# A change to a kernel

A Trainium2 kernel in Tile for eight cores. Each change is traced through the code before it is run; then its result is given, and at the end why.

## The kernel

This version passes the check below. Lines that stand in the diff are not repeated here, as marked.

~~~python
import concourse.bass as bass
import concourse.tile as tile
from concourse import mybir
from concourse.masks import make_identity
FP32 = mybir.dt.float32
BF16 = mybir.dt.bfloat16
# ... lines 7 to 14 stand in the diff
    ALLC = [list(range(8))]
    NT = 4
# ... lines 17 to 24 stand in the diff
    ):
        nc.scalar.preload_act_table_set("natural_log_exp_and_others")
        x_sb = cp.tile([128, NT, 128], BF16, name="x_sb")
        xv = ins["L0_attn_x"][:, :, :].rearrange("b p h -> p b h")
        nc.sync.dma_start(out=x_sb[:, 0, :], in_=xv[:, 0, :])
        w1_sb = cp.tile([128, NE, 512], BF16, name="w1_sb")
        w1p = cp.tile([128, NE, 512], BF16, name="w1p")
        w2_sb = cp.tile([128, NE, 4, 128], BF16, name="w2_sb")
        b2_sb = cp.tile([8, 128], BF16, name="b2_sb")
        g_sb = cp.tile([8, 128], BF16, name="g_sb")
        w1v = ins["L0_ffn_w1"][:, :, :].rearrange("e h f -> h e f")
        w2v = ins["L0_ffn_w2"][:, :, :].rearrange("e (p c) h -> p e c h", c=4)
        nc.sync.dma_start(out=w1_sb[:, 0:2, :], in_=w1v[:, 0:2, :])
        nc.scalar.dma_start(out=g_sb[:], in_=ins["L0_ffn_gate_w"][:, :])
# ... lines 39 to 54 stand in the diff
        nc.gpsimd.affine_select(
            out=T[:], in_=ident[:], pattern=[[0, 128]], compare_op=ALU.is_gt,
            fill=-1.0, base=127, channel_multiplier=-1,
        )
        nc.gpsimd.memset(T[:, 127:128], 0.0)
        cst = {}
        for i, v in enumerate((1e-5, 1e-3, -1.0)):
            cst[v] = cp.tile([128, 1], FP32, name="cst%d" % i)
            nc.gpsimd.memset(cst[v][:], v)
        neg1 = cst[-1.0]
# ... lines 65 to 71 stand in the diff
        nc.gpsimd.memset(e127[:], 0.0)
        nc.gpsimd.memset(e127[:, 127:128], 1.0)
        make_xnT("at")
        ones_row = cp.tile([1, 128], BF16, name="ones_row")
        nc.gpsimd.memset(ones_row[:], 1.0)
        make_xnT("f2")
        C = cp.tile([128, 128], BF16, name="C")
        nc.gpsimd.tensor_scalar(
            out=C[:], in0=ident[:], scalar1=-1.0 / 128, scalar2=None, op0=ALU.add
        )
        bmask = cp.tile([128, 16, 8], BF16, name="bmask")
        nc.gpsimd.memset(bmask[:], 1.0)
        nc.gpsimd.affine_select(
            out=bmask[:], in_=bmask[:], pattern=[[-8, 16], [0, 8]],
            compare_op=ALU.is_ge, fill=0.0, base=0, channel_multiplier=1,
        )
        nc.gpsimd.affine_select(
            out=bmask[:], in_=bmask[:], pattern=[[8, 16], [0, 8]],
            compare_op=ALU.is_ge, fill=0.0, base=7, channel_multiplier=-1,
        )
        dsel = cp.tile([128, 8], BF16, name="dsel")
        dself = cp.tile([128, 8], FP32, name="dself")
        nc.vector.reduce_sum(
            dself[:], ident[:].rearrange("p (h d) -> p d h", d=8), axis=AX.X
        )
        nc.gpsimd.tensor_copy(dsel[:], dself[:])
# ... lines 98 to 345 stand in the diff
~~~

## The check

Each version is built for the chip and then run in the instruction-level simulator with its race detector on. The run must end, and the outputs must be finite and agree with the reference within bounds. A version can fail by a data race, a semaphore race, a deadlock, NaN or inf, wrong values, a read of memory that it has not written, or a refusal by the build. The simulator fills memory that was never written with NaN and refuses most reads of bytes that still belong to an earlier tile. Tile gives a tile its slot at its first write; tiles of one tag take their slots in the order in which the code first writes them, while other ready work may be reordered; a deadlock over slots is found when the kernel is built.

## Change 1, to the kernel above

~~~diff
--- before.py
+++ after.py
@@ -7,8 +7,64 @@
 ALU = mybir.AluOpType
 ACTF = mybir.ActivationFunctionType
 AX = mybir.AxisListType
+ET = mybir.EngineType
 def input_shard_spec():
     return {"L0_attn_x": (None, ("core_a", "core_b", "hbm"), None)}
+class Op:
+    def __init__(self, eng, us, fn, deps, prio, alloc=None, last=None, ready=0.0):
+        self.eng = eng if isinstance(eng, dict) else {eng: us}
+        self.fn, self.deps, self.prio = fn, deps, prio
+        self.alloc = alloc
+        self.last = last
+        self.ready = ready
+        self.end = None
+        self.held = None
+LAT = {"P": 0.20, "A": 0.17, "D": 0.15, "G": 0.17}
+def list_schedule(ops, slots):
+    free = {e: 0.0 for e in "PADG"}
+    slots = {k: [0.0] * n for k, n in slots.items()}
+    users = {}
+    for o in ops:
+        o.users = 0
+    readers = {}
+    for o in ops:
+        for x in o.last or ():
+            readers[id(x)] = o
+    todo = list(ops)
+    order = []
+    while todo:
+        best = None
+        for o in todo:
+            t = o.ready
+            ok = True
+            for d, extra in o.deps:
+                if d.end is None:
+                    ok = False
+                    break
+                t = max(t, d.end + extra)
+            if not ok:
+                continue
+            if o.alloc is not None:
+                if not slots[o.alloc]:
+                    continue
+                t = max(t, min(slots[o.alloc]))
+            for e, us in o.eng.items():
+                st = max(t, free[e])
+                key = (st, o.prio, st + us)
+                if best is None or key < best[0]:
+                    best = (key, o, e, us)
+        assert best is not None, "no op can start"
+        (st, _, _), o, e, us = best
+        todo.remove(o)
+        o.end = st + us + LAT[e]
+        free[e] = st + us
+        if o.alloc is not None:
+            slots[o.alloc].remove(min(slots[o.alloc]))
+        for x in o.last or ():
+            slots[x.alloc].append(st + us + LAT[e])
+        order.append((st, len(order), o, e))
+    order.sort(key=lambda r: r[:2])
+    return [(o, e) for _, _, o, e in order]
 def kernel(tc, ins, outs):
     nc = tc.nc
     out = outs[0]
@@ -17,8 +73,8 @@
     NE = 8
     with (
         tc.sbuf_pool(name="const", bufs=1) as cp,
-        tc.sbuf_pool(name="work", bufs=3) as wp,
-        tc.sbuf_pool(name="hid", bufs=5) as hp,
+        tc.sbuf_pool(name="work", bufs=6) as wp,
+        tc.sbuf_pool(name="hid", bufs=24) as hp,
         tc.psum_pool(name="ph", bufs=3) as ph,
         tc.psum_pool(name="po", bufs=2) as po,
         tc.psum_pool(name="pt", bufs=3) as pt,
@@ -39,16 +95,22 @@
         nc.scalar.dma_start(
             out=w1p[127:128, :, :], in_=ins["L0_ffn_b1"][:, :].unsqueeze(0)
         )
+        nc.scalar.dma_start(out=b2_sb[:], in_=ins["L0_ffn_b2"][:, :])
         nc.sync.dma_start(out=x_sb[:, 1:4, :], in_=xv[:, 1:4, :])
         nc.sync.dma_start(out=w2_sb[:, 0:2, :, :], in_=w2v[:, 0:2, :, :])
-        for s in (slice(2, 4), slice(4, 8)):
+        for s in (slice(2, 4), slice(4, 6), slice(6, 8)):
             nc.sync.dma_start(out=w1_sb[:, s, :], in_=w1v[:, s, :])
             nc.sync.dma_start(out=w2_sb[:, s, :, :], in_=w2v[:, s, :, :])
-        nc.sync.dma_start(out=b2_sb[:], in_=ins["L0_ffn_b2"][:, :])
         wa = {}
         for n in ("Wq", "Wq2", "Wk", "Wk2", "Wv", "Wv2", "Wo"):
             wa[n] = cp.tile([128, 128], BF16, name="a_" + n)
             nc.sync.dma_start(out=wa[n][:], in_=ins["L0_attn_" + n][:, :])
+        bcs = {}
+        for n in ("gamma", "beta"):
+            bcs[n] = cp.tile([128, 128], BF16, name="bc_" + n)
+            nc.sync.dma_start(
+                out=bcs[n][:], in_=ins["L0_attn_" + n][:].partition_broadcast(128)
+            )
         ident = cp.tile([128, 128], BF16, name="ident")
         make_identity(nc, ident[:])
         T = cp.tile([128, 128], BF16, name="T")
@@ -65,7 +127,7 @@
         xnTs = {}
         def make_xnT(phase):
             t = cp.tile([128, NT, 128], BF16, name="xnT_" + phase)
-            nc.gpsimd.memset(t[96:128, :, :], 1.0)
+            nc.vector.memset(t[96:128, :, :], 1.0)
             xnTs[phase] = t
         make_xnT("f1")
         e127 = cp.tile([1, 128], BF16, name="e127")
@@ -98,248 +160,358 @@
         rows = cp.tile([1, 7, 128], BF16, name="rows")
         for i, n in enumerate(("bq", "bk", "bv", "bq2", "bk2", "bv2", "bo")):
             nc.gpsimd.dma_start(out=rows[:, i, :], in_=ins["L0_attn_" + n][:].unsqueeze(0))
-        bcs = {}
-        for n in ("gamma", "beta"):
-            bcs[n] = cp.tile([128, 128], BF16, name="bc_" + n)
-            nc.gpsimd.dma_start(
-                out=bcs[n][:], in_=ins["L0_attn_" + n][:].partition_broadcast(128)
-            )
-        def norm_T(src, t, phase, eng):
-            st = wp.tile([128, 6], FP32, name="st")
-            mv = wp.tile([128, 2], FP32, name="mv")
-            rs = wp.tile([128, 1], FP32, name="rs")
-            nc.vector.bn_stats(out=st[:], in_=src[:, t, :])
-            nc.vector.bn_aggr(out=mv[:], in_=st[:])
-            nc.scalar.activation(rs[:], mv[:, 1:2], ACTF.Ln, bias=cst[1e-5][:])
-            nc.scalar.activation(rs[:], rs[:], ACTF.Exp, scale=-0.5)
-            xn = wp.tile([128, 128], BF16, name="xn")
-            eng.tensor_scalar(
-                out=xn[:], in0=src[:, t, :], scalar1=mv[:, 0:1], scalar2=rs[:],
-                op0=ALU.subtract, op1=ALU.mult,
-            )
-            pT = pt.tile([128, 128], BF16, name="pT", tag="t")
-            nc.tensor.transpose(pT[:], xn[:], ident[:])
-            nc.scalar.copy(xnTs[phase][:127, t, :], pT[:127, :])
-        gw = {}
-        def gate(phase, t):
-            lg = pt.tile([128, 8], FP32, name="lg", tag="t")
-            nc.tensor.matmul(lg[:], lhsT=xnTs[phase][:, t, :], rhs=gT[:], start=True, stop=True)
-            nm = wp.tile([128, 1], FP32, name="nm")
-            nc.vector.tensor_reduce(out=nm[:], in_=lg[:], op=ALU.min, axis=AX.X)
-            ex = wp.tile([128, 8], FP32, name="ex")
-            zs = wp.tile([128, 1], FP32, name="zs")
-            nc.scalar.activation(ex[:], lg[:], ACTF.Exp, bias=nm[:], scale=-1.0, accum_out=zs[:])
-            mx = wp.tile([128, 8], FP32, name="mx")
-            nc.vector.max(out=mx[:], in_=ex[:])
-            rz = wp.tile([128, 1], FP32, name="rz")
-            nc.vector.reciprocal(rz[:], zs[:])
-            msk = wp.tile([128, 8], FP32, name="msk")
-            nc.vector.scalar_tensor_tensor(
-                out=msk[:], in0=ex[:], scalar=mx[:, 1:2], in1=ex[:], op0=ALU.is_ge, op1=ALU.mult
-            )
-            wg = wp.tile([128, 8], FP32, name="wg_%s%d" % (phase, t), bufs=1)
-            nc.vector.tensor_scalar(out=wg[:], in0=msk[:], scalar1=rz[:], scalar2=0.5, op0=ALU.mult, op1=ALU.mult)
-            wgb = wp.tile([128, 8], BF16, name="wgb_%s%d" % (phase, t), bufs=1)
-            nc.gpsimd.tensor_copy(wgb[:], wg[:])
-            gw[phase, t] = (wg, wgb)
-        def b2_base(phase, t, src):
-            wgb = gw[phase, t][1]
-            pw = pt.tile([8, 128], BF16, name="pwT", tag="t")
-            nc.tensor.transpose(pw[:], wgb[:], ident[:])
-            wgT = wp.tile([8, 128], BF16, name="wgT")
-            nc.scalar.copy(wgT[:], pw[:])
-            pb = pt.tile([128, 128], FP32, name="pb", tag="t")
-            nc.tensor.matmul(pb[:], lhsT=wgT[:], rhs=b2_sb[:], start=True, stop=True)
-            base = wp.tile([128, 128], FP32, name="base")
-            nc.vector.tensor_tensor(out=base[:], in0=pb[:], in1=src[:, t, :], op=ALU.add)
-            gw[phase, t] = (gw[phase, t][0], base)
-        ev_ctr = [0]
-        hts = {}
-        def evict_relu(dst, src):
-            k = ev_ctr[0]
-            ev_ctr[0] += 1
-            if k % 8 == 7:
-                nc.vector.tensor_scalar_max(dst, src, 0.0)
+        ops = []
+        lane = {"A": nc.scalar, "D": nc.vector, "G": nc.gpsimd}
+        def op(eng, us, fn, deps=(), prio=0.0, alloc=None, last=None, ready=0.0):
+            deps = [d if isinstance(d, tuple) else (d, 0.0) for d in deps if d is not None]
+            o = Op(eng, us, fn, deps, prio, alloc, last, ready)
+            ops.append(o)
+            return o
+        def copy(e, dst, src):
+            if e == "A":
+                nc.scalar.copy(dst, src)
             else:
-                nc.scalar.activation(dst, src, ACTF.Relu)
-        def up(phase, t, e):
-            p = ph.tile([128, 4, 128], FP32, name="p_h")
-            for c in range(4):
-                nc.tensor.matmul(p[:, c, :], lhsT=w1p[:, e, c::4], rhs=xnTs[phase][:, t, :], start=True, stop=True)
-            hT = hp.tile([128, 4, 128], BF16, name="hT")
-            evict_relu(hT[:], p[:])
-            hts[phase, t, e] = hT
-        def down(phase, t, e, acc, dst=None):
-            hT = hts.pop((phase, t, e))
-            p = po.tile([128, 128], FP32, name="p_o")
-            for c in range(4):
-                nc.tensor.matmul(p[:], lhsT=hT[:, c, :], rhs=w2_sb[:, e, c, :], start=(c == 0), stop=(c == 3))
-            wg, base = gw[phase, t]
-            nc.vector.scalar_tensor_tensor(
-                out=(acc[:, t, :] if (e < NE - 1 or dst is None) else dst),
-                in0=p[:], scalar=wg[:, e : e + 1],
-                in1=(base[:] if e == 0 else acc[:, t, :]), op0=ALU.mult, op1=ALU.add,
-            )
+                lane[e].tensor_copy(dst, src)
+        EV = {"A": 0.158, "D": 0.198}
+        B = {}
+        def sb(key, shape, dt, name, bufs=None):
+            kw = {} if bufs is None else {"bufs": bufs}
+            B[key] = wp.tile(shape, dt, name=name, **kw)
+            return B[key]
+        def ps(key, pool, shape, dt, name, tag):
+            B[key] = pool.tile(shape, dt, name=name, tag=tag)
+            return B[key]
+        def norm(src, t, phase, deps, prio, ready=0.0):
+            K = (phase, t)
+            def f_stats(e):
+                nc.vector.bn_stats(out=sb(("st", K), [128, 6], FP32, "st")[:], in_=src[:, t, :])
+            def f_aggr(e):
+                nc.vector.bn_aggr(out=sb(("mv", K), [128, 2], FP32, "mv")[:], in_=B["st", K][:])
+            def f_ln(e):
+                nc.scalar.activation(sb(("rs", K), [128, 1], FP32, "rs")[:], B["mv", K][:, 1:2], ACTF.Ln, bias=cst[1e-5][:])
+            def f_exp(e):
+                nc.scalar.activation(B["rs", K][:], B["rs", K][:], ACTF.Exp, scale=-0.5)
+            def f_xn(e):
+                nc.vector.tensor_scalar(
+                    out=sb(("xn", K), [128, 128], BF16, "xn")[:], in0=src[:, t, :],
+                    scalar1=B["mv", K][:, 0:1], scalar2=B["rs", K][:], op0=ALU.subtract, op1=ALU.mult,
+                )
+            def f_T(e):
+                nc.tensor.transpose(ps(("pT", K), pt, [128, 128], BF16, "pT", "t")[:], B["xn", K][:], ident[:])
+            def f_copy(e):
+                copy(e, xnTs[phase][:127, t, :], B["pT", K][:127, :])
+            a = op("D", 0.202, f_stats, deps, prio, ready=ready)
+            b = op("D", 0.075, f_aggr, [a], prio)
+            c = op("A", 0.188, f_ln, [b], prio)
+            d = op("A", 0.094, f_exp, [c], prio)
+            x = op("D", 0.256, f_xn, [d], prio)
+            p = op("P", 0.066, f_T, [x], prio, alloc="t")
+            return op(EV, 0, f_copy, [p], prio, last=[p])
+        def gate(phase, t, dep, prio):
+            K = ("g" + phase, t)
+            def f_lg(e):
+                lg = ps(("lg", K), pt, [128, 8], FP32, "lg", "t")
+                nc.tensor.matmul(lg[:], lhsT=xnTs[phase][:, t, :], rhs=gT[:], start=True, stop=True)
+            def f_nm(e):
+                nc.vector.tensor_reduce(out=sb(("nm", K), [128, 1], FP32, "nm")[:], in_=B["lg", K][:], op=ALU.min, axis=AX.X)
+            def f_ex(e):
+                ex = sb(("ex", K), [128, 8], FP32, "ex")
+                zs = sb(("zs", K), [128, 1], FP32, "zs")
+                nc.scalar.activation(ex[:], B["lg", K][:], ACTF.Exp, bias=B["nm", K][:], scale=-1.0, accum_out=zs[:])
+            def f_mx(e):
+                nc.vector.max(out=sb(("mx", K), [128, 8], FP32, "mx")[:], in_=B["ex", K][:])
+            def f_rz(e):
+                nc.vector.reciprocal(sb(("rz", K), [128, 1], FP32, "rz")[:], B["zs", K][:])
+            def f_msk(e):
+                nc.vector.scalar_tensor_tensor(
+                    out=sb(("msk", K), [128, 8], FP32, "msk")[:], in0=B["ex", K][:], scalar=B["mx", K][:, 1:2],
+                    in1=B["ex", K][:], op0=ALU.is_ge, op1=ALU.mult,
+                )
+            def f_wg(e):
+                wg = sb(("wg", phase, t), [128, 8], FP32, "wg_%s%d" % (phase, t), bufs=1)
+                nc.vector.tensor_scalar(out=wg[:], in0=B["msk", K][:], scalar1=B["rz", K][:], scalar2=0.5, op0=ALU.mult, op1=ALU.mult)
+            def f_wgb(e):
+                lane[e].tensor_copy(sb(("wgb", K), [128, 8], BF16, "wgb")[:], B["wg", phase, t][:])
+            def f_pw(e):
+                nc.tensor.transpose(ps(("pw", K), pt, [8, 128], BF16, "pwT", "t")[:], B["wgb", K][:], ident[:])
+            def f_wgT(e):
+                copy(e, sb(("wgT", K), [8, 128], BF16, "wgT")[:], B["pw", K][:])
+            a = op("P", 0.025, f_lg, [dep, gT_ready], prio, alloc="t")
+            b = op("D", 0.073, f_nm, [a], prio)
+            c = op("A", 0.244, f_ex, [b], prio, last=[a])
+            d = op("D", 0.077, f_mx, [c], prio)
+            r = op("D", 0.075, f_rz, [c], prio)
+            m = op("D", 0.138, f_msk, [d], prio)
+            w = op("D", 0.133, f_wg, [m, r], prio)
+            v = op({"D": 0.07, "G": 0.13}, 0, f_wgb, [w], prio + 2)
+            p = op("P", 0.03, f_pw, [v], prio + 2, alloc="t")
+            q = op(EV, 0, f_wgT, [p], prio + 2, last=[p])
+            return w, q
+        def ffn(phase, t, src, acc, dst, xn_op, wg_ops, u0, src_op, w_ready):
+            w_op, wgT_op = wg_ops
+            K = (phase, t)
+            def f_pb(e):
+                pb = ps(("pb", K), pt, [128, 128], FP32, "pb", "t")
+                nc.tensor.matmul(pb[:], lhsT=B["wgT", ("g" + phase, t)][:], rhs=b2_sb[:], start=True, stop=True)
+            def f_b2(e):
+                nc.vector.tensor_tensor(out=acc[:, t, :], in0=B["pb", K][:], in1=acc[:, t, :], op=ALU.add)
+            stt = None
+            for ex in range(NE):
+                u = u0 + ex
+                KE = (phase, t, ex)
+                def f_up(e, ex=ex, KE=KE):
+                    p = ps(("h", KE), ph, [128, 4, 128], FP32, "p_h", "p_h")
+                    for c in range(4):
+                        nc.tensor.matmul(p[:, c, :], lhsT=w1p[:, ex, c::4], rhs=xnTs[phase][:, t, :], start=True, stop=True)
+                def f_relu(e, KE=KE):
+                    hT = hp.tile([128, 4, 128], BF16, name="hT")
+                    B["hT", KE] = hT
+                    if e == "A":
+                        nc.scalar.activation(hT[:], B["h", KE][:], ACTF.Relu)
+                    else:
+                        nc.vector.tensor_scalar_max(hT[:], B["h", KE][:], 0.0)
+                def f_down(e, ex=ex, KE=KE):
+                    p = ps(("o", KE), po, [128, 128], FP32, "p_o", "p_o")
+                    hT = B["hT", KE]
+                    for c in range(4):
+                        nc.tensor.matmul(p[:], lhsT=hT[:, c, :], rhs=w2_sb[:, ex, c, :], start=(c == 0), stop=(c == 3))
+                def f_stt(e, ex=ex, KE=KE):
+                    nc.vector.scalar_tensor_tensor(
+                        out=(dst if (dst is not None and ex == NE - 1) else acc[:, t, :]),
+                        in0=B["o", KE][:], scalar=B["wg", phase, t][:, ex : ex + 1],
+                        in1=(src if ex == 0 else acc)[:, t, :], op0=ALU.mult, op1=ALU.add,
+                    )
+                r1, r2 = w_ready[ex]
+                a = op("P", 0.263, f_up, [xn_op, w1_ops[ex]], u, alloc="h")
+                b = op({"A": 0.478, "D": 0.598}, 0, f_relu, [a], u, last=[a])
+                c = op("P", 0.263, f_down, [b], u - 1, alloc="o", ready=r2)
+                stt = op("D", 0.263, f_stt, [c, stt, w_op, src_op], u - 1, last=[c])
+                if ex == 4:
+                    p = op("P", 0.066, f_pb, [wgT_op], u, alloc="t")
+                    stt = op("D", 0.202, f_b2, [p, stt], u, last=[p])
+            return stt
+        T0 = 8.5
+        xr = [11.2 - T0] + [13.0 - T0] * 3
+        w_ready = [(12.5, 14.0)] * 2 + [(14.9, 15.7)] * 2 + [(16.5, 17.3)] * 2 + [(18.1, 18.9)] * 2
+        w_ready = [(r1 - T0, r2 - T0) for r1, r2 in w_ready]
+        gT = cp.tile([128, 8], BF16, name="gT")
+        gT0 = cp.tile([128, 8], BF16, name="gT0")
+        def f_pg(e):
+            nc.tensor.transpose(ps("pg", pt, [128, 8], BF16, "pg", "t")[:], g_sb[:], ident[:8, :8])
+        def f_gT0(e):
+            nc.vector.tensor_copy(gT0[:], B["pg"][:])
+        def f_pg2(e):
+            nc.tensor.matmul(ps("pg2", pt, [128, 8], FP32, "pg2", "t")[:], lhsT=T[:], rhs=gT0[:], start=True, stop=True)
+        def f_gT(e):
+            nc.vector.tensor_scalar(out=gT[:], in0=B["pg2"][:], scalar1=-1.0, scalar2=None, op0=ALU.mult)
+        a = op("P", 0.03, f_pg, [], -50, alloc="t", ready=11.6 - T0)
+        b = op("D", 0.07, f_gT0, [a], -50, last=[a])
+        c = op("P", 0.03, f_pg2, [b], -50, alloc="t", ready=12.1 - T0)
+        gT_ready = op("D", 0.07, f_gT, [c], -50, last=[c])
+        w1_ops = []
+        for ex in range(NE):
+            def f_prep(e, ex=ex):
+                pw = ps(("pw1", ex), ph, [128, 512], FP32, "pw1", "p_h")
+                nc.tensor.matmul(pw[:], lhsT=T[:], rhs=w1_sb[:, ex, :], start=True, stop=True)
+            def f_prep2(e, ex=ex):
+                copy(e, w1p[:127, ex, :], B["pw1", ex][:127, :])
+            a = op("P", 0.263, f_prep, [], ex - 2.5, alloc="h", ready=w_ready[ex][0])
+            w1_ops.append(op({"A": 0.478, "D": 0.598}, 0, f_prep2, [a], ex - 2.5, last=[a]))
+        wf = cp.tile([128, 3, 128], BF16, name="wf")
+        Woc = cp.tile([128, 2, 128], BF16, name="Woc")
+        R = cp.tile([128, 2, 128], BF16, name="R")
+        aw_r = 20.0 - T0
+        wf_ops = []
+        for i, n in enumerate(("q", "k", "v")):
+            def f1(e, i=i, n=n):
+                pw = ps(("wt", i), pt, [128, 128], FP32, "pwt", "t")
+                nc.tensor.matmul(pw[:], lhsT=wa["W" + n][:], rhs=T[:], start=True, stop=False)
+                nc.tensor.matmul(pw[:], lhsT=rows[:, i, :], rhs=e127[:], start=False, stop=True)
+            def f2(e, i=i, n=n):
+                copy(e, sb(("wT", i), [128, 128], BF16, "wT")[:], B["wt", i][:])
+            def f3(e, i=i, n=n):
+                pw2 = ps(("w2", i), pt, [128, 128], FP32, "pw2", "t")
+                nc.tensor.matmul(pw2[:], lhsT=B["wT", i][:], rhs=wa["W" + n + "2"][:], start=True, stop=False)
+                nc.tensor.matmul(pw2[:], lhsT=e127[:], rhs=rows[:, 3 + i, :], start=False, stop=(i == 2))
+                if i < 2:
+                    nc.tensor.matmul(pw2[:], lhsT=e127[:], rhs=ones_row[:], start=False, stop=True)
+            def f4(e, i=i, n=n):
+                copy(e, wf[:, i, :], B["w2", i][:])
+            pr = 6 + i
+            a = op("P", 0.13, f1, [], pr, alloc="t", ready=aw_r + 0.3 * i)
+            b = op(EV, 0, f2, [a], pr, last=[a])
+            c = op("P", 0.2, f3, [b], pr, alloc="t")
+            wf_ops.append(op(EV, 0, f4, [c], pr, last=[c]))
+        def f_o1(e):
+            nc.tensor.transpose(ps("pwo", pt, [128, 128], BF16, "pwo", "t")[:], wa["Wo"][:], ident[:])
+        def f_o2(e):
+            copy(e, sb("woT", [128, 128], BF16, "woT", bufs=1)[:], B["pwo"][:])
+        def f_r1(e):
+            pw = ps("prt", pt, [128, 128], FP32, "pwt", "t")
+            nc.tensor.matmul(pw[:], lhsT=ident[:], rhs=T[:], start=True, stop=False)
+            nc.tensor.matmul(pw[:], lhsT=rows[:, 6, :], rhs=e127[:], start=False, stop=True)
+        def f_r2(e):
+            copy(e, sb("RT", [128, 128], BF16, "RT", bufs=1)[:], B["prt"][:])
+        a = op("P", 0.066, f_o1, [], 12, alloc="t", ready=aw_r + 1.2)
+        woT_op = op(EV, 0, f_o2, [a], 12, last=[a])
+        a = op("P", 0.13, f_r1, [], 12, alloc="t", ready=aw_r + 1.2)
+        RT_op = op(EV, 0, f_r2, [a], 12, last=[a])
+        wo_ops = []
+        for nm, dst, d in (("woT", Woc, woT_op), ("RT", R, RT_op)):
+            def f1(e, nm=nm):
+                pw2 = ps(("pc", nm), pt, [128, 128], FP32, "pw2", "t")
+                nc.tensor.matmul(pw2[:], lhsT=B[nm][:], rhs=C[:], start=True, stop=True)
+            def f2(e, nm=nm, dst=dst):
+                copy(e, dst[:, 0, :], B["pc", nm][:])
+            def f3(e, dst=dst):
+                nc.gpsimd.tensor_tensor(out=dst[:, 1, :], in0=dst[:, 0, :], in1=bcs["gamma"][:], op=ALU.mult)
+            a = op("P", 0.066, f1, [d], 12, alloc="t")
+            b = op(EV, 0, f2, [a], 12, last=[a])
+            wo_ops.append(op("G", 0.383, f3, [b], 12, ready=aw_r + 2))
         x1 = cp.tile([128, NT, 128], FP32, name="x1")
         x1b = cp.tile([128, NT, 128], FP32, name="x1b")
         x2 = cp.tile([128, NT, 128], FP32, name="x2")
         x3 = cp.tile([128, NT, 128], FP32, name="x3")
-        LAG = 2
-        units = [(p_, t, e) for p_ in ("f1", "f2") for t in range(NT) for e in range(NE)]
-        gT = cp.tile([128, 8], BF16, name="gT")
-        norm_T(x_sb, 0, "f1", nc.vector)
-        pg = pt.tile([128, 8], BF16, name="pg", tag="t")
-        nc.tensor.transpose(pg[:], g_sb[:], ident[:8, :8])
-        gT0 = cp.tile([128, 8], BF16, name="gT0")
-        nc.vector.tensor_copy(gT0[:], pg[:])
-        pg2 = pt.tile([128, 8], FP32, name="pg2", tag="t")
-        nc.tensor.matmul(pg2[:], lhsT=T[:], rhs=gT0[:], start=True, stop=True)
-        nc.vector.tensor_scalar(out=gT[:], in0=pg2[:], scalar1=-1.0, scalar2=None, op0=ALU.mult)
-        def prep_w1(e):
-            pw = ph.tile([128, 512], FP32, name="pw1", tag="p_h")
-            nc.tensor.matmul(pw[:], lhsT=T[:], rhs=w1_sb[:, e, :], start=True, stop=True)
-            if e % 2 == 0:
-                nc.vector.tensor_copy(w1p[:127, e, :], pw[:127, :])
-            else:
-                nc.scalar.copy(w1p[:127, e, :], pw[:127, :])
-        wf = cp.tile([128, 3, 128], BF16, name="wf")
-        Woc = cp.tile([128, 2, 128], BF16, name="Woc")
-        R = cp.tile([128, 2, 128], BF16, name="R")
-        def attn_weights():
-            for i, n in enumerate(("q", "k", "v")):
-                pw = pt.tile([128, 128], FP32, name="pwt", tag="t")
-                nc.tensor.matmul(pw[:], lhsT=wa["W" + n][:], rhs=T[:], start=True, stop=False)
-                nc.tensor.matmul(pw[:], lhsT=rows[:, i, :], rhs=e127[:], start=False, stop=True)
-                wT = wp.tile([128, 128], BF16, name="wT")
-                nc.vector.tensor_copy(wT[:], pw[:])
-                pw2 = pt.tile([128, 128], FP32, name="pw2", tag="t")
-                nc.tensor.matmul(pw2[:], lhsT=wT[:], rhs=wa["W" + n + "2"][:], start=True, stop=False)
-                nc.tensor.matmul(pw2[:], lhsT=e127[:], rhs=rows[:, 3 + i, :], start=False, stop=(i == 2))
-                if i < 2:
-                    nc.tensor.matmul(pw2[:], lhsT=e127[:], rhs=ones_row[:], start=False, stop=True)
-                nc.scalar.copy(wf[:, i, :], pw2[:])
-        def attn_weights2():
-            pw = pt.tile([128, 128], BF16, name="pwo", tag="t")
-            nc.tensor.transpose(pw[:], wa["Wo"][:], ident[:])
-            woT = wp.tile([128, 128], BF16, name="wT")
-            nc.scalar.copy(woT[:], pw[:])
-            pw = pt.tile([128, 128], FP32, name="pwt", tag="t")
-            nc.tensor.matmul(pw[:], lhsT=ident[:], rhs=T[:], start=True, stop=False)
-            nc.tensor.matmul(pw[:], lhsT=rows[:, 6, :], rhs=e127[:], start=False, stop=True)
-            RT = wp.tile([128, 128], BF16, name="wT")
-            nc.scalar.copy(RT[:], pw[:])
-            for w_, dst in ((woT, Woc), (RT, R)):
-                pw2 = pt.tile([128, 128], FP32, name="pw2", tag="t")
-                nc.tensor.matmul(pw2[:], lhsT=w_[:], rhs=C[:], start=True, stop=True)
-                nc.scalar.copy(dst[:, 0, :], pw2[:])
-                nc.gpsimd.tensor_tensor(out=dst[:, 1, :], in0=dst[:, 0, :], in1=bcs["gamma"][:], op=ALU.mult)
         vT = cp.tile([128, NT, 128], BF16, name="vT")
         sS = cp.tile([128, NT, 8], FP32, name="sS")
         sall = cp.tile([128, NT, 8, 8], FP32, name="sall")
-        def attn_a(t, cc):
-            norm_T(x1, t, "at", nc.vector)
+        def attn(t, x1_op, prio):
+            K = t
             xnT = xnTs["at"][:, t, :]
-            p = pt.tile([128, 384], FP32, name="p_qkv", tag="t")
-            nc.tensor.matmul(p[:], lhsT=xnT, rhs=wf[:].rearrange("p a b -> p (a b)"), start=True, stop=True)
-            e1 = wp.tile([128, 256], BF16, name="e1")
-            nc.scalar.activation(e1[:], p[:, :256], ACTF.Exp, bias=neg1[:])
-            qk = wp.tile([128, 256], BF16, name="qk")
-            nc.vector.scalar_tensor_tensor(
-                out=qk[:], in0=e1[:], scalar=1.0, in1=p[:, :256], op0=ALU.min, op1=ALU.max
-            )
-            pS = pt.tile([128, 128], FP32, name="pS", tag="t")
-            nc.tensor.matmul(pS[:], lhsT=qk[:, 128:], rhs=qk[:, :128], start=True, stop=True)
-            Sm = wp.tile([128, 128], BF16, name="Sm")
-            nc.vector.tensor_tensor(out=Sm[:], in0=pS[:], in1=bmask[:].rearrange("p a b -> p (a b)"), op=ALU.mult)
-            pc = pt.tile([128, 8], FP32, name="pc", tag="t")
-            nc.tensor.matmul(pc[:], lhsT=Sm[:], rhs=dsel[:], start=True, stop=True)
-            nc.vector.tensor_copy(sS[:, t, :], pc[:])
-            inc = cc.remote_dma_broadcast_einops(
-                sall[:, t, :, :], sS[:, t, :], remote_sem=cc.sems[t], repeat="R p f -> S p R f"
-            )
-            cc.wait_inc(cc.sems[t], inc, acquire=[sall[:, t, :, :]])
-            prod = wp.tile([128, 128], FP32, name="prod")
-            nc.gpsimd.tensor_tensor(out=prod[:], in0=qk[:, :128], in1=qk[:, 128:], op=ALU.mult)
-            qs = wp.tile([128, 16], FP32, name="qs")
-            nc.vector.reduce_sum(qs[:], prod[:].rearrange("p (h d) -> p h d", d=8), axis=AX.X)
-            nc.vector.tensor_scalar_add(qs[:], qs[:], 1e-6)
-            nc.vector.reciprocal(qs[:], qs[:])
-            vb = wp.tile([128, 128], BF16, name="vb")
-            nc.vector.tensor_tensor(
-                out=vb[:].rearrange("p (h d) -> p h d", d=8),
-                in0=p[:, 256:].rearrange("p (h d) -> p h d", d=8),
-                in1=qs[:].unsqueeze(2).to_broadcast([128, 16, 8]), op=ALU.mult,
-            )
-            pv = pt.tile([128, 128], BF16, name="pv", tag="t")
-            nc.tensor.transpose(pv[:], vb[:], ident[:])
-            nc.scalar.copy(vT[:, t, :], pv[:])
-            nc.gpsimd.tensor_tensor(out=x1b[:, t, :], in0=x1[:, t, :], in1=bcs["beta"][:], op=ALU.add)
-        def attn_b(t):
-            s8 = wp.tile([128, 8], FP32, name="s8")
-            nc.vector.reduce_sum(s8[:], sall[:, t, :, :].rearrange("p r f -> p f r"), axis=AX.X)
-            ST = wp.tile([128, 16, 8], BF16, name="ST")
-            nc.gpsimd.tensor_tensor(
-                out=ST[:], in0=bmask[:], in1=s8[:].unsqueeze(1).to_broadcast([128, 16, 8]), op=ALU.mult
-            )
-            pM = pt.tile([128, 256], FP32, name="pM", tag="t")
-            nc.tensor.matmul(pM[:], lhsT=ST[:].rearrange("p a b -> p (a b)"), rhs=Woc[:].rearrange("p a b -> p (a b)"), start=True, stop=True)
-            M = wp.tile([128, 256], BF16, name="M")
-            nc.scalar.copy(M[:], pM[:])
-            py = pt.tile([128, 2, 128], FP32, name="py", tag="t")
-            pyf = py[:].rearrange("p a b -> p (a b)")
-            nc.tensor.matmul(pyf, lhsT=xnTs["at"][:, t, :], rhs=R[:].rearrange("p a b -> p (a b)"), start=True, stop=False)
-            nc.tensor.matmul(pyf, lhsT=vT[:, t, :], rhs=M[:], start=False, stop=True)
-            ss = wp.tile([128, 1], FP32, name="ss")
-            junk = wp.tile([128, 128], BF16, name="junk")
-            nc.scalar.activation(junk[:], py[:, 0, :], ACTF.Square, accum_out=ss[:])
-            rs = wp.tile([128, 1], FP32, name="rs3")
-            nc.scalar.activation(rs[:], ss[:], ACTF.Ln, bias=cst[1e-3][:], scale=1.0 / 128)
-            nc.scalar.activation(rs[:], rs[:], ACTF.Exp, scale=-0.5)
-            nc.vector.scalar_tensor_tensor(
-                out=x2[:, t, :], in0=py[:, 1, :], scalar=rs[:], in1=x1b[:, t, :], op0=ALU.mult, op1=ALU.add
-            )
-            norm_T(x2, t, "f2", nc.vector)
-            gate("f2", t)
-            b2_base("f2", t, x2)
+            def f_x1b(e):
+                nc.gpsimd.tensor_tensor(out=x1b[:, t, :], in0=x1[:, t, :], in1=bcs["beta"][:], op=ALU.add)
+            def f_qk(e):
+                p = ps(("qk", K), pt, [128, 256], FP32, "p_qk", "t")
+                nc.tensor.matmul(p[:], lhsT=xnT, rhs=wf[:, 0:2, :].rearrange("p a b -> p (a b)"), start=True, stop=True)
+            def f_e1(e):
+                nc.scalar.activation(sb(("e1", K), [128, 256], BF16, "e1")[:], B["qk", K][:], ACTF.Exp, bias=neg1[:])
+            def f_mm(e):
+                nc.vector.scalar_tensor_tensor(
+                    out=sb(("qks", K), [128, 256], BF16, "qks")[:], in0=B["e1", K][:], scalar=1.0,
+                    in1=B["qk", K][:], op0=ALU.min, op1=ALU.max,
+                )
+            def f_prod(e):
+                q = B["qks", K]
+                nc.gpsimd.tensor_tensor(out=sb(("prod", K), [128, 128], FP32, "prod")[:], in0=q[:, :128], in1=q[:, 128:], op=ALU.mult)
+            def f_S(e):
+                q = B["qks", K]
+                nc.tensor.matmul(ps(("S", K), pt, [128, 128], FP32, "pS", "t")[:], lhsT=q[:, 128:], rhs=q[:, :128], start=True, stop=True)
+            def f_Sm(e):
+                nc.vector.tensor_tensor(
+                    out=sb(("Sm", K), [128, 128], BF16, "Sm")[:], in0=B["S", K][:],
+                    in1=bmask[:].rearrange("p a b -> p (a b)"), op=ALU.mult,
+                )
+            def f_pc(e):
+                nc.tensor.matmul(ps(("pcs", K), pt, [128, 8], FP32, "pcs", "t")[:], lhsT=B["Sm", K][:], rhs=dsel[:], start=True, stop=True)
+            def f_sS(e):
+                nc.vector.tensor_copy(sS[:, t, :], B["pcs", K][:])
+            def f_send(e):
+                inc = cc.remote_dma_broadcast_einops(
+                    sall[:, t, :, :], sS[:, t, :], remote_sem=cc.sems[t], repeat="R p f -> S p R f"
+                )
+                cc.wait_inc(cc.sems[t], inc, acquire=[sall[:, t, :, :]])
+            def f_qs(e):
+                nc.vector.reduce_sum(sb(("qs", K), [128, 16], FP32, "qs")[:], B["prod", K][:].rearrange("p (h d) -> p h d", d=8), axis=AX.X)
+            def f_eps(e):
+                nc.vector.tensor_scalar_add(B["qs", K][:], B["qs", K][:], 1e-6)
+            def f_rcp(e):
+                nc.vector.reciprocal(B["qs", K][:], B["qs", K][:])
+            def f_pv(e):
+                nc.tensor.matmul(ps(("pv", K), pt, [128, 128], FP32, "p_v", "t")[:], lhsT=xnT, rhs=wf[:, 2, :], start=True, stop=True)
+            def f_vb(e):
+                nc.vector.tensor_tensor(
+                    out=sb(("vb", K), [128, 128], BF16, "vb")[:].rearrange("p (h d) -> p h d", d=8),
+                    in0=B["pv", K][:].rearrange("p (h d) -> p h d", d=8),
+                    in1=B["qs", K][:].unsqueeze(2).to_broadcast([128, 16, 8]), op=ALU.mult,
+                )
+            def f_vT(e):
+                nc.tensor.transpose(ps(("pvT", K), pt, [128, 128], BF16, "pT", "t")[:], B["vb", K][:], ident[:])
+            def f_vTc(e):
+                copy(e, vT[:, t, :], B["pvT", K][:])
+            xa = norm(x1, t, "at", [x1_op], prio)
+            xb = op("G", 0.383, f_x1b, [x1_op], prio + 3, ready=aw_r + 2)
+            qk = op("P", 0.131, f_qk, [xa, wf_ops[0], wf_ops[1]], prio, alloc="t")
+            e1 = op("A", 0.264, f_e1, [qk], prio)
+            mm = op("D", 0.335, f_mm, [e1], prio, last=[qk])
+            pr = op("G", 0.383, f_prod, [mm], prio + 1)
+            S = op("P", 0.066, f_S, [mm], prio, alloc="t")
+            Sm = op("D", 0.202, f_Sm, [S], prio, last=[S])
+            pc = op("P", 0.025, f_pc, [Sm], prio, alloc="t")
+            sc = op("D", 0.073, f_sS, [pc], prio, last=[pc])
+            snd = op("G", 0.1, f_send, [sc], prio)
+            qs = op("D", 0.202, f_qs, [pr], prio + 1)
+            ep = op("D", 0.077, f_eps, [qs], prio + 1)
+            rc = op("D", 0.169, f_rcp, [ep], prio + 1)
+            pv = op("P", 0.066, f_pv, [rc, wf_ops[2]], prio + 1, alloc="t")
+            vb = op("D", 0.202, f_vb, [pv], prio + 1, last=[pv])
+            vt = op("P", 0.066, f_vT, [vb], prio + 1, alloc="t")
+            vc = op(EV, 0, f_vTc, [vt], prio + 1, last=[vt])
+            def f_s8(e):
+                nc.vector.reduce_sum(sb(("s8", K), [128, 8], FP32, "s8")[:], sall[:, t, :, :].rearrange("p r f -> p f r"), axis=AX.X)
+            def f_ST(e):
+                nc.gpsimd.tensor_tensor(
+                    out=sb(("ST", K), [128, 16, 8], BF16, "ST")[:], in0=bmask[:],
+                    in1=B["s8", K][:].unsqueeze(1).to_broadcast([128, 16, 8]), op=ALU.mult,
+                )
+            def f_pM(e):
+                nc.tensor.matmul(
+                    ps(("pM", K), pt, [128, 256], FP32, "pM", "t")[:], lhsT=B["ST", K][:].rearrange("p a b -> p (a b)"),
+                    rhs=Woc[:].rearrange("p a b -> p (a b)"), start=True, stop=True,
+                )
+            def f_M(e):
+                copy(e, sb(("M", K), [128, 256], BF16, "M")[:], B["pM", K][:])
+            def f_py(e):
+                py = ps(("py", K), pt, [128, 2, 128], FP32, "py", "t")
+                pyf = py[:].rearrange("p a b -> p (a b)")
+                nc.tensor.matmul(pyf, lhsT=xnT, rhs=R[:].rearrange("p a b -> p (a b)"), start=True, stop=False)
+                nc.tensor.matmul(pyf, lhsT=vT[:, t, :], rhs=B["M", K][:], start=False, stop=True)
+            def f_sq(e):
+                junk = sb(("junk", K), [128, 128], BF16, "junk")
+                ss = sb(("ss", K), [128, 1], FP32, "ss")
+                nc.scalar.activation(junk[:], B["py", K][:, 0, :], ACTF.Square, accum_out=ss[:])
+            def f_ln(e):
+                nc.scalar.activation(sb(("r3", K), [128, 1], FP32, "rs3")[:], B["ss", K][:], ACTF.Ln, bias=cst[1e-3][:], scale=1.0 / 128)
+            def f_exp(e):
+                nc.scalar.activation(B["r3", K][:], B["r3", K][:], ACTF.Exp, scale=-0.5)
+            def f_x2(e):
+                nc.vector.scalar_tensor_tensor(
+                    out=x2[:, t, :], in0=B["py", K][:, 1, :], scalar=B["r3", K][:], in1=x1b[:, t, :],
+                    op0=ALU.mult, op1=ALU.add,
+                )
+            pb_ = prio + 4
+            s8 = op("D", 0.135, f_s8, [(snd, 1.6)], pb_)
+            st = op("G", 0.383, f_ST, [s8], pb_)
+            pM = op("P", 0.131, f_pM, [st, wo_ops[0]], pb_, alloc="t")
+            M = op({"A": 0.264, "D": 0.33}, 0, f_M, [pM], pb_, last=[pM])
+            py = op("P", 0.263, f_py, [M, vc, wo_ops[1]], pb_, alloc="t")
+            sq = op("A", 0.251, f_sq, [py], pb_)
+            ln = op("A", 0.188, f_ln, [sq], pb_)
+            ee = op("A", 0.094, f_exp, [ln], pb_)
+            x2o = op("D", 0.263, f_x2, [ee, xb], pb_, last=[py])
+            xn2 = norm(x2, t, "f2", [x2o], pb_)
+            return x2o, xn2, gate("f2", t, xn2, pb_)
         obs = cp.tile([128, NT, 128], BF16, name="obs")
         oall = [cp.tile([128, 8, 128], BF16, name="oall%d" % t) for t in range(NT)]
         outv = out[:, :, :].rearrange("b (r p) f -> p b r f", r=8)
+        no_wait = [(0.0, 0.0)] * NE
+        second = []
+        xns = [norm(x_sb, t, "f1", [], 8 * t - 60 if t == 0 else 8 * t - 7, ready=xr[t]) for t in range(NT)]
+        gates = [gate("f1", t, xns[t], 8 * t - 40 if t == 0 else 8 * t - 6) for t in range(NT)]
+        for t in range(NT):
+            x1_op = ffn("f1", t, x_sb, x1, None, xns[t], gates[t], 8 * t, None, w_ready if t == 0 else no_wait)
+            second.append(attn(t, x1_op, 8 * t - 100))
+        for t in range(NT):
+            x2o, xn2, g2 = second[t]
+            o_op = ffn("f2", t, x2, x3, obs[:, t, :], xn2, g2, 32 + 8 * t, x2o, no_wait)
+            def f_out(e, t=t):
+                inc = cc.remote_dma_broadcast_einops(
+                    oall[t][:], obs[:, t, :], remote_sem=cc.sems[4 + t], repeat="R p f -> S p R f"
+                )
+                cc.wait_inc(cc.sems[4 + t], inc, acquire=[oall[t][:]])
+                nc.sync.dma_start(out=outv[:, t, :, :], in_=oall[t][:])
+            op("G", 0.1, f_out, [o_op], 0)
+        order = list_schedule(ops, {"h": 3, "o": 2, "t": 3})
         with tc.collective(replica_groups=ALLC, shared_outs=[sall[:]] + [o[:] for o in oall], sems=8) as cc:
-            prep_w1(0)
-            gate("f1", 0)
-            prep_w1(1)
-            for t in range(1, NT):
-                norm_T(x_sb, t, "f1", nc.vector)
-            for i, u in enumerate(units):
-                p_, t, e = u
-                if p_ == "f1" and t == 0 and e + LAG < NE:
-                    prep_w1(e + LAG)
-                if i == 0:
-                    for k in range(LAG):
-                        up(*units[k])
-                    b2_base("f1", 0, x_sb)
-                if i + LAG < len(units):
-                    up(*units[i + LAG])
-                down(p_, t, e, x1 if p_ == "f1" else x3, dst=(obs[:, t, :] if p_ == "f2" else None))
-                if p_ == "f1" and t < NT - 1 and e == 3:
-                    gate("f1", t + 1)
-                    b2_base("f1", t + 1, x_sb)
-                if e == NE - 1:
-                    if p_ == "f1":
-                        if t == 0:
-                            attn_weights()
-                        attn_a(t, cc)
-                        if t == 0:
-                            attn_weights2()
-                        if t == 2:
-                            attn_b(0)
-                        if t == 3:
-                            attn_b(1)
-                    else:
-                        inc = cc.remote_dma_broadcast_einops(
-                            oall[t][:], obs[:, t, :], remote_sem=cc.sems[4 + t], repeat="R p f -> S p R f"
-                        )
-                        cc.wait_inc(cc.sems[4 + t], inc, acquire=[oall[t][:]])
-                        nc.sync.dma_start(out=outv[:, t, :, :], in_=oall[t][:])
-                        if t < 2:
-                            attn_b(t + 2)
+            with tc.manual_schedule(engines={ET.PE, ET.Activation, ET.DVE, ET.Pool}):
+                for o, e in order:
+                    o.fn(e)
~~~

### Trace

1. The hunks, in order.
 - New `Op`, `LAT` and `list_schedule`: plain Python that orders closures. No device effect.
 - Pools: `wp` bufs 3→6, `hp` 5→24; PSUM pools stay 3+2+3.
 - DMA moves: `b2_sb` to the scalar queue, w1/w2 experts 4–7 split in two, `bcs` gamma and beta from gpsimd to sync.
 - `make_xnT`: memset moves from gpsimd to vector.
 - `norm`, `gate`, `ffn`, `attn` and the weight preparation become ops; b2 is added after expert 4; q/k and v become separate matmuls.
 - The ops are emitted inside `tc.manual_schedule` for PE, ACT, DVE and Pool; sends use sems t and 4+t.

2. Are the moved DMAs legal? The Trainium skill's DMA page ties casts during a DMA to gpsimd. gamma and beta land in BF16 tiles from sync. The `Wq` family, x, w1 and w2 already go from sync into BF16 tiles, and b1 and the gate weight from scalar. The dtypes of gamma and beta themselves are not printed, but no printed line sets them apart from the other inputs. Slices 2:4, 4:6 and 6:8 with the earlier 0:2 cover all eight experts.

3. The memset `t[96:128, :, :]` on vector writes SBUF from partition 96, and the copies later write rows :127. Row 127 keeps 1.0, as the bias row needs. Tile tracks that overlap.

4. Space: `hT` is 4·128·2 = 1024 bytes, so 24 slots take 24 KiB. The `wp` tags are at most 512 bytes per tile, and six of each stay far from 208 KiB. `p_h` fills one 2 KiB bank, `py` takes 1 KiB of one, and 3+2+3 = 8 banks.

5. Does emission ever read a `B` key, or a tile, before its writer? An op is eligible only after every dependency has an `end`, and starts no earlier than that end, so sorting by start keeps producers first.
 - norm: stats → aggr → ln → exp → xn → T → copy, a full chain. `f_xn` reads `mv` and `rs`, both behind it.
 - gate: `f_wg` depends on `m` and `r`; `f_wgT` on `f_pw`; `f_lg` on `gT_ready`, which is bound before `gate` is called.
 - ffn: `f_up` waits for `xn_op` and `w1_ops[ex]`; `f_stt` for down, the previous stt, `w_op` and `src_op`.
 - attn: `f_py` waits for M, vc and `wo_ops[1]`; `f_pM` for ST and `wo_ops[0]`; `f_x2` for ee and xb; `f_s8` for the send.
 No edge is missing. `cc` is read only when the closures run, inside its `with`.

6. Late binding of loop variables: `f_up`, `f_relu`, `f_down` and `f_stt` carry `ex=ex` or `KE=KE`; weight closures carry `i=i`, `n=n`, `nm=nm`, `dst=dst`; `f_out` has `t=t`. The other functions close over call arguments. All are bound correctly.

7. Values of the FFN. Expert 0: `in1=(src if ex == 0 else acc)`, writing acc. Experts 1–4 chain through acc. After 4, `f_b2` adds pb to acc, and `stt` becomes that op, so expert 5 follows it. Expert 7 writes `dst` for f2 (obs) and acc for f1. The sum has the old terms: src, wgb·b2 and eight wg·p_o. The 0.5 is in wg, and wgb copies wg. v is now `xnT` times `wf[:, 2, :]`, the columns formerly at 256:384.

8. PSUM slots in the fixed order. Each `alloc="t"` op has exactly one later `last`: pg→gT0, pg2→gT, lg→ex (after nm), pT, pwT, pb→b2, wt, w2, pwo, prt, pc, qk→mm, S, pcs, pv, pvT, pM, py→x2. A new allocation starts only at or after a modelled release, so three live "t" tiles are never exceeded in emission order. The language's scheduler takes a slot from a free pool, so the long-lived pb does not impose a rotation.

9. Can the list scheduler run dry and hit `assert best is not None`? pb depends only on wgT and keeps a "t" slot until expert 4's stt. Suppose pb of t0, t1 and t2 hold all three. Gate 3 then waits, and two downs of t3 could hold both "o" slots with no `w_op`; that would stall. But downs that become possible when an "o" slot frees share a start time, and the lower prio wins: t0's are −1..6, t1's 7..14, t3's 23..30. Around 15.7 to 17.3 the DVE has stts of t0 to t2 and relus to do, and those downs win. A t3 pair would be needed with no earlier down ready. The full timeline is long enough that this stays unlikely rather than excluded.

10. SBUF slots are not modelled by `list_schedule`. Attention tags such as `e1`, `qks`, `Sm`, `vb`, `ST` and `M` are written four times each, under six. `wT` is written three times. Gate tags are written eight times: the seventh `wgT`, for f2, comes after attention of a third tile, long after pb of f1 t0. Norm tags have twelve writes, but an f1 norm ends before x1 of a later tile exists, so few are alive together.

11. `hT` has 24 slots and 64 writes. Early, ups run ahead of w2: two experts of t0 at 12.5 and more as w1 arrives. Relus are bounded by ACT at 0.478 and DVE at 0.598, which also do eight preps, norms, gates and stts. Over 6.4 µs that is about 20 large evictions including the preps, while downs drain from 14.0 on. Twenty-four is not reached by this count. Later PE is the limit, at 0.526 per unit, with downs preferred.

12. Sends: `f_send` writes `sall[:, t]` under sem t, and `f_out` uses 4+t; eight distinct sems, one use each. The wait directly follows its own send on every core, and all cores emit the same order, so no core waits before having sent. `f_s8` is emitted after the acquire, so it reads landed data.

13. Engine legality: Pool ops (prod, ST, x1b, the gamma product, wgb) touch only SBUF; the PSUM page forbids Pool there. Every `copy` from PSUM is given EV, hence A or D. `scalar_tensor_tensor` reads one PSUM tensor each; `f_mm` has SBUF e1 plus PSUM qk. The two-group `py` accumulation is two adjacent PE matmuls.

14. Weighing: nothing followed through to a fault. The riskiest new access is the slot reuse under the fixed order, chiefly pb's long hold on "t". The `last=[p]` on `f_b2`, together with allocation only after a release, closes the order; a residual chance remains in the scheduler's assertion or in an unmodelled SBUF slot. The forecast is a pass.

Verdict before the run: it passes the check (chance of passing: 72 in 100).

### Result

The version passed the check.

## Why change 1 passed

A near version deadlocked:

~~~text
concourse.bass_interp.DeadlockException: Deadlock detected!
Tile hT_817 (needed by I-818, InstTensorScalarPtr from kernel.py::272) is waiting for a slot of tag 'hT' (without tag= or offset=, a tile's tag is its name) of pool 'hid' (bufs=6); all of that tag's slots are held by hT_745, hT_755, hT_771, hT_778, hT_789, hT_806.
Tile p_h_841 (needed by I-842, InstMatmult from kernel.py::265) is waiting for a slot of tag 'p_h' (without tag= or offset=, a tile's tag is its name) of pool 'ph' (bufs=3); all of that tag's slots are held by p_h_800, p_h_812, p_h_833.
If the tiles on a line above must be live at the same time, raise bufs= for their tag or give some of them another tag.
[cut]
~~~

From that version to this one:

~~~diff
--- before.py
+++ after.py
@@ -74,6 +74,6 @@
     with (
         tc.sbuf_pool(name="const", bufs=1) as cp,
-        tc.sbuf_pool(name="work", bufs=4) as wp,
-        tc.sbuf_pool(name="hid", bufs=6) as hp,
+        tc.sbuf_pool(name="work", bufs=6) as wp,
+        tc.sbuf_pool(name="hid", bufs=24) as hp,
         tc.psum_pool(name="ph", bufs=3) as ph,
         tc.psum_pool(name="po", bufs=2) as po,
~~~

Most likely place to break: the `hT` tag. `tc.manual_schedule` emits PE, Activation, DVE and Pool work in the order of `list_schedule`, whose slot model is only `{"h": 3, "o": 2, "t": 3}`. No SBUF tag is in it, so ups may be placed well ahead of downs. A down needs `alloc="o"`, released only by `f_stt`, while 64 `hT` tiles are written in all.

The line that holds it is `tc.sbuf_pool(name="hid", bufs=24)`. With six slots the build stopped. An InstTensorScalarPtr, likely the DVE form of `f_relu`, waited for `hT` with all six slots held. A matmul, likely in `f_up`, waited for `p_h` with all three held. The fixed order likely puts that up before a down that would free an `hT`, closing the circle. The message gives the waits and holders; the order inside the circle is inferred from the code.

The rule comes from code and message: a fixed order must fit the slots of every tag it writes. PSUM tags fit, since a slot taken from `slots[o.alloc]` is returned only by `last`. The same near change also raised `work` from 4 to 6, which the message does not show to be needed.

On a chip. No chip run of this version is shown, and a pass in the simulator leaves that open.

The trace in hindsight. Step 11 decided it, by an estimated bound rather than a replay of the order; step 14 instead ranked `pb` on "t" as riskiest.

Step 12, "The wait directly follows its own send": `cc.wait_inc` by default executes nothing; it makes later accesses of the `acquire=` buffer wait, so `f_s8` is still safe.

Step 13, "`scalar_tensor_tensor` reads one PSUM tensor each": `f_msk` reads none. "The two-group `py` accumulation": one group, `start=True, stop=False` then `start=False, stop=True`. "Every `copy` from PSUM is given EV": `f_prep2` and `f_M` get dictionaries of their own, which also hold only A and D, so the conclusion stands.

Step 6, "The other functions close over call arguments": `f_prep` and `f_prep2` carry `ex=ex`, and functions such as `f_pg` and `f_o1` close over kernel variables that are not rebound, so the bindings are still right.

Step 10's early end of f1 norms is a guess. The result settles step 9's doubt, since the assertion did not fire, and the slot doubts of steps 10 and 11.

To carry over. When a hand-written scheduler fixes engine order, compare its slot table with every pool tag. For a tag it leaves out, such as `hT`, check how far producers run ahead of the consumers that free slots.
